# A change to a kernel

A Trainium2 kernel in raw Bass for eight cores. Each change is traced through the code before it is run; then its result is given, and at the end why.

## The kernel

This version passes the check below. Parts that the changes do not touch are left out, as marked.

~~~python
import collections
import numpy as np
import ml_dtypes
import concourse.bass as bass
import concourse.mybir as mybir
from concourse.bass_utils import run_bass_kernel_spmd
F32 = mybir.dt.float32
BF16 = mybir.dt.bfloat16
U32 = mybir.dt.uint32
U16 = mybir.dt.uint16
AF = mybir.ActivationFunctionType
ALU = mybir.AluOpType
# ... lines 13 to 32 left out
SEMS = {
# ... lines 34 to 39 left out
    "zmm": 0, "zev": 0, "tail": 0, "halo": 0, "conv": 0, "xv": 0, "gate": 0, "pmm": 0, "pp": 0,
    "turn": 0, "frac": 0, "abs": 0, "cos": 0, "val": 0, "scan": 0, "carry": 0, "sq": 0,
    "msq": 0, "pe": 0, "ln_m": 0, "rn": 0, "gr": 0, "y": 0,
    "outmm": 0, "mul1": 0, "add1": 0, "sums": 0, "var1": 0, "rstd1": 0, "norm1": 0,
# ... lines 44 to 46 left out
    "d_cs": 0, "d_wp": 2, "d_wv": 0, "proj": 0, "pev": 0, "rotmm": 0, "rt": 0, "rope": 0, "psq": 0,
    "selmm": 0, "nrm": 0, "vones": 0, "vmm": 0, "vev_v": 0, "vev_a": 0, "bnd_v": 0, "bnd_a": 0,
    "bnd_t": 0,
    "d_wm": 0, "d_af": 2, "wset": 0, "wsc": 0, "wex": 0, "wmul": 0, "wpv": 0, "wn": 0,
    "wcp": 0,
    "d_xo": 2, "d_out": 2, "d_wdT": 0, "fset": 0, "un": 0, "ev": 0, "s2": 0, "nm": 0, "red": 0,
# ... lines 53 to 56 left out
class Ctx:
# ... lines 58 to 61 left out
    def din(self, name, shape, dt=F32):
        self.H[name] = self.nc.dram_tensor(name, list(shape), dt, kind="ExternalInput").ap()
    def dout(self, name, shape, dt=F32):
        self.H[name] = self.nc.dram_tensor(name, list(shape), dt, kind="ExternalOutput").ap()
    def dtmp(self, name, shape, dt=F32):
        self.H[name] = self.nc.dram_tensor(name, list(shape), dt, kind="Internal").ap()
    def sbuf(self, name, shape, dt):
        cm = self.nc.sbuf_tensor(name, list(shape), dt)
        h = cm.__enter__()
        self.held.append(cm)
        return h
    def psum(self, name, shape):
        cm = self.nc.psum_tensor(name, list(shape), F32)
        h = cm.__enter__()
        self.held.append(cm)
# ... lines 77 to 79 left out
    def free_to(self, mark):
        while len(self.held) > mark:
            self.held.pop().__exit__(None, None, None)
    def semaphores(self):
        cms, fields = [], []
        def one(name):
            cms.append(self.nc.semaphore(name))
            return cms[-1].__enter__()
        for name, n in SEMS.items():
            fields.append([one(f"{name}{i}") for i in range(n)] if n else one(name))
        self.S = Sems(*fields)
# ... lines 91 to 173 left out
def host_l1_consts():
# ... lines 175 to 186 left out
    for hh in range(2):
        for d in range(16):
            cosf[hh * 64 + d] = np.cos(ang[d % 8])
# ... lines 190 to 264 left out
def front_sync(sy, K):
    S, H = K.S, K.H
    wv = H["L0_ffn_weight"].rearrange("(k n p) d -> k p n d", p=128, n=2)
    xv = H["x0"].rearrange("(k n p) d -> k p n d", p=128, n=2)
    def load_pair(n):
        sy.dma_start(out=K.xt[n % 3][:].rearrange("p (n d) -> p n d", n=2),
                     in_=wv[n] if n < 4 else xv[n - 4]).then_inc(S.d_xt[n % 3], 16)
# ... lines 272 to 313 left out
    it, kind = n // 2, n % 2
# ... lines 315 to 317 left out
def front_gpsimd(gp, K):
    S, H = K.S, K.H
# ... lines 320 to 331 left out
    S = K.S
    ve.tensor_scalar(out=dst, in0=src, scalar1=10.0, scalar2=None, op0=ALU.min).then_inc(S.ht_v)
    ve.wait_ge(S.ht_a, 2 * i + 1)
    ve.tensor_scalar(out=tmp, in0=dst, scalar1=1.0, scalar2=None, op0=ALU.add).then_inc(S.ht_v)
# ... lines 336 to 338 left out
    ve.scalar_tensor_tensor(out=tmp, in0=dst, scalar=-1.0, in1=tmp, op0=ALU.add,
                            op1=ALU.mult).then_inc(S.ht_v)
def half_tanh_scalar(sc, K, i, dst, tmp):
    S = K.S
    sc.wait_ge(S.ht_v, 4 * i + 1)
    sc.activation(dst, dst, AF.Exp, bias=0.0, scale=8.0).then_inc(S.ht_a)
    sc.wait_ge(S.ht_v, 4 * i + 4)
    sc.activation(dst, tmp, AF.Exp, bias=0.0, scale=0.5 * LN2).then_inc(S.ht_a)
def quant(ve, K, m, src, out, f_s, wide, early=None, late=None):
    S, c, qs = K.S, K.vc, K.qs
# ... lines 349 to 353 left out
    ve.tensor_reduce(amax, s3, AX.X, ALU.max, apply_absolute_value=True).then_inc(*c.next())
# ... lines 355 to 361 left out
        ve.tensor_scalar(out=scl, in0=scl, scalar1=0.25, scalar2=1e-30,
                         op0=ALU.mult, op1=ALU.max).then_inc(*c.next())
    else:
        ve.tensor_scalar(out=K.pwq[:], in0=amax, scalar1=0.25, scalar2=None,
                         op0=ALU.mult).then_inc(*c.next())
        ve.tensor_scalar(out=scl, in0=amax, scalar1=f_s, scalar2=1e-30,
                         op0=ALU.mult, op1=ALU.max).then_inc(*c.next())
# ... lines 369 to 380 left out
    ve.tensor_scalar(out=qc[:], in0=qc[:], scalar1=1.0, scalar2=96.0,
                     op0=ALU.max, op1=ALU.mult).then_inc(*c.next())
# ... lines 383 to 389 left out
    ve.tensor_scalar(out=q1[:], in0=q1[:], scalar1=6.0, scalar2=-6.0,
                     op0=ALU.min, op1=ALU.max).then_inc(*c.next())
# ... lines 392 to 396 left out
    S, c, fac, fb, fbh, lst = K.S, K.vc, K.fac, K.fb, K.fbh, K.lst
# ... lines 398 to 400 left out
        ve.tensor_scalar(out=L[:, 4:6], in0=L[:, 0:2], scalar1=-1.0 / D, scalar2=None,
                         op0=ALU.mult).then_inc(S.mom_v)
# ... lines 403 to 405 left out
        ve.scalar_tensor_tensor(out=L[:, 6:8], in0=L[:, 2:4], scalar=1.0 / D, in1=L[:, 6:8],
                                op0=ALU.mult, op1=ALU.subtract).then_inc(S.mom_v)
# ... lines 408 to 431 left out
    ve.tensor_scalar(out=fac[:, 3:4], in0=fac[:, 1:2], scalar1=0.25, scalar2=None, op0=ALU.mult)
# ... lines 433 to 436 left out
        ve.tensor_scalar(out=fb[r:r + 1, :], in0=fb[r:r + 1, :], scalar1=fac[r:r + 1, 2:3],
                         scalar2=None, op0=ALU.mult).then_inc(*c.next())
# ... lines 439 to 455 left out
    S, c, dv3, svec, qa = K.S, K.vc, K.dv3, K.svec, K.qa
# ... lines 457 to 462 left out
    ve.tensor_scalar(out=dv3[:, 0:3], in0=dv3[:, 0:3], scalar1=dv3[:, 3:4], scalar2=None,
                     op0=ALU.mult).then_inc(S.tw_v)
# ... lines 465 to 467 left out
    ve.tensor_scalar(out=K.dv128[:, 3:4], in0=K.dv128[:, 2:3], scalar1=-1.0, scalar2=None,
                     op0=ALU.mult)
    ve.tensor_scalar(out=K.thd[:], in0=K.thd[:], scalar1=float(1.0 / (2 * np.pi)),
                     scalar2=None, op0=ALU.mult)
    for j in range(8):
        ve.tensor_scalar(out=K.wyb[:, j * 128:(j + 1) * 128],
                         in0=K.wy_f[:, j * 128:(j + 1) * 128], scalar1=K.nsr[:, j:j + 1],
                         scalar2=None, op0=ALU.mult)
# ... lines 476 to 479 left out
    ve.tensor_scalar(out=sr_c, in0=sr_z[:, 0:T], scalar1=svec[:, 0:1], scalar2=None,
                     op0=ALU.mult).then_inc(*c.next())
    for tap in range(1, 4):
        ve.wait_ge(*c.last())
        ve.scalar_tensor_tensor(out=sr_c, in0=sr_z[:, tap:T + tap], scalar=svec[:, tap:tap + 1],
                                in1=sr_c, op0=ALU.mult, op1=ALU.add).then_inc(*c.next())
    ve.wait_ge(*c.last())
    ve.tensor_scalar(out=sr_c, in0=sr_c, scalar1=svec[:, 4:5], scalar2=svec[:, 6:7],
                     op0=ALU.add, op1=ALU.mult).then_inc(*c.next())
    ve.wait_ge(*c.last())
    ve.tensor_scalar(out=sr_c, in0=sr_c, scalar1=20.0, scalar2=-20.0, op0=ALU.min,
                     op1=ALU.max).then_inc(*c.next())
# ... lines 492 to 494 left out
    ve.scalar_tensor_tensor(out=sr_c, in0=K.negt, scalar=svec[:, 7:8], in1=sr_c, op0=ALU.mult,
                            op1=ALU.add).then_inc(S.tw_v)
# ... lines 497 to 500 left out
    ve.tensor_scalar(out=sr_d, in0=sr_d, scalar1=1e-4, scalar2=None,
                     op0=ALU.max).then_inc(*c.next())
    ve.wait_ge(*c.last())
    ve.scalar_tensor_tensor(out=sr_d, in0=sr_d, scalar=256.0 * 1e-5, in1=sr_d, op0=ALU.mult,
                            op1=ALU.mult).then_inc(*c.next())
# ... lines 506 to 510 left out
    S, lst, PS = K.S, K.lst, K.PS
# ... lines 512 to 574 left out
    sc.activation(K.sr_c, K.sr_c, AF.Exp, bias=0.0, scale=1.0).then_inc(S.tw_a)
def front_tensor(te, K):
    S, PS, xn_fm = K.S, K.PS, K.xn_fm
# ... lines 578 to 616 left out
NI = 16
def alloc_rec(K):
    K.zr = [K.sbuf(f"zr{i}", (128, W + 4), BF16) for i in TWO]
    K.ztail = K.sbuf("ztail", (128, 16 * 4), BF16)
    K.xv = [K.sbuf(f"xv{i}", (128, W), F32) for i in TWO]
    K.gate = [K.sbuf(f"gate{i}", (128, W), BF16) for i in TWO]
    K.pp = [K.sbuf(f"pp{i}", (128, W), BF16) for i in TWO]
    K.ut = K.sbuf("ut", (128, W), F32)
    K.frac = [K.sbuf(f"frac{i}", (128, W), F32) for i in TWO]
# ... lines 626 to 629 left out
    K.sq = [[K.sbuf(f"sq{r}{i}", (128, W), BF16) for i in TWO] for r in TWO]
    K.carr = K.sbuf("carr", (128, 64), F32)
    K.lst1 = K.sbuf("lst1", (128, 16 * 8), F32)
    K.rn = K.sbuf("rn", (128, W), BF16)
    K.gr = K.sbuf("gr", (128, W), BF16)
# ... lines 635 to 637 left out
    K.sums_x = [(K.sbuf("sgt", (128, D), F32), K.sbuf("xres", (128, D), F32)),
                (K.xv[0], K.xv[1]), (K.frac[0], K.frac[1])]
# ... lines 640 to 649 left out
def next_kind(s):
    it, m = divmod(s, 4)
    return m - 1 if m in (1, 2) and it + 1 < NI else None
def rec_pairs():
    order = [("z", 0), ("c", 0), ("z", 1), ("c", 1), ("p", 0)]
    for s in range(NS):
        it, m = divmod(s, 4)
        if next_kind(s) is not None:
            n = 2 * (it + 1) + next_kind(s)
            order += [("z", n), ("c", n)]
        if m == 2 and it + 1 < NI:
            order.append(("p", it + 1))
        j, q = divmod(s - 35, 4)
        if q == 0 and 0 <= j < 7:
            order.append(("o", j))
# ... lines 665 to 667 left out
def rec_gpsimd(gp, K):
    S, z = K.S, K.zr
    def halo(n):
        h, c, kind = n // 16, n // 2 % 8, n % 2
        fc = c + 8 * kind
        if n >= 2:
            gp.wait_ge(S.conv, n - 1)
        if h == 0:
            gp.memset(z[kind][:, 0:3], 0.0).then_inc(S.halo)
            gp.wait_ge(S.zev, n + 1)
            gp.tensor_copy(K.ztail[:, fc * 4:fc * 4 + 3], z[kind][:, W:W + 3]).then_inc(S.tail)
        else:
            if n == 16:
                gp.wait_ge(S.tail, 16)
            gp.tensor_copy(z[kind][:, 0:3], K.ztail[:, fc * 4:fc * 4 + 3]).then_inc(S.halo)
    def next_weight(n):
        if n + 3 < 2 * NI:
            gp.wait_ge(S.conv, n + 1)
# ... lines 686 to 690 left out
    for s in range(NS):
        it, m = divmod(s, 4)
        if next_kind(s) is not None:
            halo(2 * (it + 1) + next_kind(s))
        if s < 32:
            for r in TWO:
                ci = 2 * s + r
                gp.wait_ge(S.scan, ci + 1)
                gp.tensor_copy(K.carr[:, ci:ci + 1],
                               K.cs[r][s % 2][:, W - 1:W]).then_inc(S.carry)
        if next_kind(s) is not None:
# ... lines 702 to 705 left out
def rec_sync(sy, K):
    S = K.S
    xr = K.H["x0"].rearrange("(n p) d -> n p d", p=128)
    x1v = K.H["x1"].rearrange("(n p) d -> n p d", p=128)
    def load_x(i):
        k, last = out_place(i)
        if k:
            sy.wait_ge(S.frac, 64)
            sy.wait_ge(S.turn, 64)
            sy.wait_ge(S.abs, 64)
        if last is not None:
# ... lines 717 to 722 left out
    def turn(i):
# ... lines 724 to 729 left out
    for s in range(NS):
# ... lines 731 to 735 left out
        if q == 2 and 0 <= j < 8:
            turn(j)
# ... lines 738 to 742 left out
    for i in range(8, 18):
# ... lines 744 to 747 left out
        if i > 8:
            turn(i - 2)
# ... lines 750 to 752 left out
def rec_tensor(te, K):
    S, PS, xn_fm, wz, zr, kexp = K.S, K.PS, K.xn_fm, K.wz, K.zr, K.kexp
    order = rec_pairs()
    at = {key: i for i, key in enumerate(order)}
    freed = {"z": lambda n: (S.zev, n + 1),
             "c": lambda n: (S.gate if n % 2 else S.xv, n // 2 + 1),
             "p": lambda it: (S.pp, it + 1), "o": lambda j: (S.mul1, j + 1)}
# ... lines 760 to 775 left out
    def project_conv(n):
# ... lines 777 to 785 left out
        mm.then_inc(S.conv)
# ... lines 787 to 794 left out
    def contract(s):
        it, m = divmod(s, 4)
# ... lines 797 to 804 left out
        te.wait_ge(S.sq, s + 1)
        for r in TWO:
            for s2 in TWO:
                mm = te.matmul(K.PM[:, s2 * 512:(s2 + 1) * 512], K.bones[:],
                               K.sq[r][k][:, s2 * 512:(s2 + 1) * 512],
# ... lines 810 to 822 left out
        il = i % 8
        te.wait_ge(S.y, 8 * (i // 8) + 8)
        for s in TWO:
            for c in range(8):
                mm = te.matmul(P[:, s * 512:(s + 1) * 512],
                               y_of(K, i // 8, c)[:, il * 128:(il + 1) * 128],
                               K.wout[:, c * D + s * 512:c * D + s * 512 + 512],
                               start=(c == 0), stop=(c == 7))
        mm.then_inc(S.outmm)
    for n in TWO:
        project_z(n)
        project_conv(n)
    poly(0)
    for s in range(NS):
        it, m = divmod(s, 4)
        kind = next_kind(s)
        if kind is not None:
            project_z(2 * (it + 1) + kind)
        if s > 0:
            contract(s - 1)
        if kind is not None:
            project_conv(2 * (it + 1) + kind)
        if m == 2 and it + 1 < NI:
            poly(it + 1)
        j, q = divmod(s - 35, 4)
        if q == 0 and 0 <= j < 7:
            P = pair("o", j)
            if j == 0:
                te.wait_ge(S.d_wout, 16)
            project_out(j, P)
    contract(NS - 1)
    project_out(7, pair("o", 7))
    last = at["o", 7]
    for i in range(8, 16):
        if i >= 12:
            te.wait_ge(S.mul1, i - 3)
        elif i >= 10:
            te.wait_ge(*((S.y, 16) if i == 10 else (S.ln_m, 16)))
        else:
            was, k = order[last] if last % 2 == i % 4 else order[last - 1]
            te.wait_ge(*freed[was](k))
        project_out(i, PS[:, (i % 4) * 1024:(i % 4 + 1) * 1024])
def rec_scalar(sc, K):
    S, xv, frac, sqd = K.S, K.xv, K.frac, K.sqd
    at = {key: i for i, key in enumerate(rec_pairs())}
# ... lines 868 to 876 stand in the diff
    def conv_out(n):
        it, kind = n // 2, n % 2
        b, fc = it % 2, it % 8 + 8 * kind
# ... lines 880 to 906 stand in the diff
            sc.wait_ge(*sqd_free.pop())
        sc.activation(sqd[:], frac[k][:], AF.Abs, bias=0.0, scale=1.0).then_inc(S.abs)
# ... lines 909 to 915 stand in the diff
            sc.wait_ge(S.pe, s - 1)
        sc.wait_ge(S.scan, 2 * s + 2)
        sc.activation(K.sq[0][k][:], K.cs[0][k][:], AF.Square, bias=0.0, scale=1.0)
# ... lines 919 to 927 stand in the diff
        sc.activation(K.rn[:], sqd[:], AF.Exp, bias=0.0, scale=-0.5).then_inc(S.rn)
# ... lines 929 to 935 stand in the diff
        sc.wait_ge(*K.ac.last())
        sc.activation(sqd[:], g[:], AF.Square, bias=0.0, scale=1.0,
                      accum_out=L[:, 1:2]).then_inc(S.sums)
        sqd_free.append((S.sums, i + 1))
    def inv_std(i):
        L = K.lst1[:, i * 8:(i + 1) * 8]
        sc.wait_ge(S.var1, i + 1)
        sc.activation(L[:, 4:5], L[:, 3:4], AF.Ln, bias=K.epst[:, 0:1],
                      scale=1.0).then_inc(*K.ac.next())
        sc.wait_ge(*K.ac.last())
        sc.activation(L[:, 5:6], L[:, 4:5], AF.Exp, bias=0.0, scale=-0.5).then_inc(S.rstd1)
    for n in TWO:
        z_in(n)
        conv_out(n)
    turn(0)
    sincos(0)
    turn(1)
    for s in range(NS):
        it, m = divmod(s, 4)
        kind = next_kind(s)
        if s > 0:
            squares(s - 1)
        if m == 1 and it > 0:
            scale_of(it - 1)
            if 0 <= it - 9 < 8:
                inv_std(it - 9)
        if kind is not None:
            z_in(2 * (it + 1) + kind)
        if s + 1 < NS:
            sincos(s + 1)
        if s + 2 < NS:
            turn(s + 2)
        if kind is not None:
            conv_out(2 * (it + 1) + kind)
        j, q = divmod(s - 35, 4)
        if q == 1 and 0 <= j < 8:
            sums(j)
    squares(NS - 1)
    scale_of(NI - 1)
    sums(7)
    for i in range(8, 18):
        if i < 16:
            sums(i)
        if i < 17:
            inv_std(i - 1)
def rec_vector(ve, K):
    S, c_, PS, dv, ut, frac, xv = K.S, K.vc, K.PS, K.dv128, K.ut, K.frac, K.xv
    at = {key: i for i, key in enumerate(rec_pairs())}
    def poly(it):
        b = it % 2
        ve.wait_ge(S.xv, it + 1)
        ve.tensor_scalar(out=ut[:], in0=xv[b][:], scalar1=dv[:, 3:4], scalar2=dv[:, 1:2],
                         op0=ALU.mult, op1=ALU.add).then_inc(*c_.next())
        ve.wait_ge(*c_.last())
        ve.tensor_tensor(ut[:], xv[b][:], ut[:], ALU.mult).then_inc(*c_.next())
        ve.wait_ge(S.pmm, it + 1)
        ve.wait_ge(*c_.last())
        ve.scalar_tensor_tensor(out=K.pp[b][:], in0=ut[:], scalar=dv[:, 0:1],
                                in1=pair_of(K, at["p", it]), op0=ALU.add,
                                op1=ALU.mult).then_inc(S.pp)
    def whole(s):
        ve.wait_ge(S.turn, s + 1)
        ve.tensor_scalar(out=frac[s % 2][:], in0=frac[s % 2][:], scalar1=MAGIC, scalar2=None,
                         op0=ALU.subtract).then_inc(*c_.next())
    def rest(s, n):
        it, m = divmod(s, 4)
        c, b = it % 8, it % 2
        ve.wait_ge(S.v_chain, n)
        ve.scalar_tensor_tensor(out=frac[s % 2][:], in0=xv[b][:],
                                scalar=K.thd[:, c * 4 + m:c * 4 + m + 1], in1=frac[s % 2][:],
                                op0=ALU.mult, op1=ALU.subtract).then_inc(S.frac)
# ... lines 1007 to 1013 stand in the diff
        ve.tensor_tensor(K.vr[r][:], K.pp[it % 2][:], (K.sn if r else K.cn)[s % 2][:],
                         ALU.mult).then_inc(S.val)
# ... lines 1016 to 1048 stand in the diff
        ve.wait_ge(S.d_x[k], 16 * d_x_count(i))
        ve.wait_ge(S.mul1, i + 1)
        ve.tensor_tensor(g[:], g[:], x[:], ALU.add).then_inc(S.add1)
    def moments(i):
        L = K.lst1[:, i * 8:(i + 1) * 8]
        ve.wait_ge(S.sums, i + 1)
        ve.tensor_scalar(out=L[:, 2:3], in0=L[:, 0:1], scalar1=-1.0 / D, scalar2=None,
                         op0=ALU.mult).then_inc(*c_.next())
        ve.wait_ge(*c_.last())
        ve.tensor_tensor(L[:, 3:4], L[:, 2:3], L[:, 2:3], ALU.mult).then_inc(*c_.next())
        ve.wait_ge(*c_.last())
        ve.scalar_tensor_tensor(out=L[:, 3:4], in0=L[:, 1:2], scalar=1.0 / D, in1=L[:, 3:4],
                                op0=ALU.mult, op1=ALU.subtract).then_inc(S.var1)
    def normalize(i):
        g, L = K.sums_x[out_place(i)[0]][0], K.lst1[:, i * 8:(i + 1) * 8]
        ve.wait_ge(S.rstd1, i + 1)
        ve.tensor_scalar(out=K.g0[:, i * D:(i + 1) * D], in0=g[:], scalar1=L[:, 2:3],
                         scalar2=L[:, 5:6], op0=ALU.add, op1=ALU.mult).then_inc(S.norm1)
    poly(0)
    whole(0)
    rest(0, c_.n)
    for s in range(NS):
        it, m = divmod(s, 4)
        nxt = s + 1 < NS
        values(s, 0)
        if nxt:
            whole(s + 1)
        n = c_.n
        values(s, 1)
        if nxt:
            rest(s + 1, n)
        scan(s, 0)
        if m == 1 and it > 0:
            finish_y(it - 1)
        scan(s, 1)
        if m == 2 and it + 1 < NI:
            poly(it + 1)
        j, q = divmod(s - 35, 4)
        if q == 0 and 0 <= j < 7:
            out(j, pair_of(K, at["o", j]))
        if q == 1 and 0 <= j < 8:
            moments(j)
        if q == 2 and 0 <= j < 8:
            normalize(j)
    out(7, pair_of(K, at["o", 7]))
    finish_y(NI - 1)
# ... lines 1095 to 1137 left out
def moe_sync(sy, K):
    S, H = K.S, K.H
# ... lines 1140 to 1158 left out
def moe_gpsimd(gp, K):
    S, H = K.S, K.H
# ... lines 1161 to 1173 left out
    S, PS, X = K.S, K.PS, K.xn_fm
# ... lines 1175 to 1220 left out
    S, PS = K.S, K.PS
# ... lines 1222 to 1234 left out
    S, c, PS, um = K.S, K.vc, K.PS, K.um
# ... lines 1236 to 1286 left out
                for r in (0, 32):
                    ve.tensor_copy(b[r:r + 1, :],
                                   K.bf_f[r:r + 1, k * 1024:(k + 1) * 1024]).then_inc(*c.next())
                ve.wait_ge(*c.last())
                ve.tensor_tensor(b[32:33, :], K.bf_f[32:33, k * 1024:(k + 1) * 1024],
                                 b[32:33, :], ALU.subtract).then_inc(S.bias1)
def alloc_attn(K):
    K.A3 = K.sbuf("A3", (128, 3 * 3072), BF16)
    K.wp = [K.wgu0[:, i * 1024:(i + 1) * 1024] for i in TWO]
    K.raw = [K.wgu0[:, 2048 + i * 1024:3072 + i * 1024] for i in TWO]
def alloc_proj(K):
    K.cosf = K.sbuf("cosf", (128, T), BF16)
    K.sinf = K.sbuf("sinf", (128, T), BF16)
    K.wv = K.RK[:, 0:8192]
    K.rtt = K.sbuf("rtt", (128, 1024), BF16)
def wp_chunk(n):
    return n if n < 16 else 16 + (n - 16) // 2 + 8 * (n % 2 == 0)
def load_wp(gp, K, n):
    gp.dma_start(out=K.wp[n % 2], in_=K.H["l1_wproj"][wp_chunk(n)]).then_inc(K.S.d_wp[n % 2], 16)
def proj_gpsimd(gp, K):
    S = K.S
    gp.wait_ge(S.umm, 32)
    gp.wait_ge(S.inter, 32)
    load_wp(gp, K, 0)
    load_wp(gp, K, 1)
    gp.wait_ge(S.down, 16)
    for s in TWO:
        gp.dma_start(out=K.wv[:, s * 4096:(s + 1) * 4096],
                     in_=K.H["l1_wv"][s]).then_inc(S.d_wv, 16)
    for oc in range(16):
        gp.wait_ge(S.proj, 2 * oc + 2)
        load_wp(gp, K, oc + 2)
def proj_sync(sy, K):
    S, H = K.S, K.H
    sy.wait_ge(S.umm, 32)
    sy.wait_ge(S.inter, 32)
    sy.dma_start(out=K.cosf[:], in_=H["c_cosf"][:, :]).then_inc(S.d_cs, 16)
    sy.dma_start(out=K.sinf[:], in_=H["c_sinf"][:, :]).then_inc(S.d_cs, 16)
def value_evicted(e, K, i):
    e.wait_ge(K.S.vev_a if i % 2 else K.S.vev_v, i // 2 + 1)
def proj_tensor(te, K):
    S, PS, X = K.S, K.PS, K.xn_fm
    def project(n):
        oc, hf, b = n // 2, n % 2, n % 2
        if hf == 0:
# ... lines 1332 to 1339 stand in the diff
                mm = te.matmul(PS[:, b * 1024 + s * 512:b * 1024 + (s + 1) * 512],
                               K.wp[oc % 2][:, dc * 128:(dc + 1) * 128], X[:, o:o + 512],
                               start=(dc == 0), stop=(dc == 7))
        mm.then_inc(S.proj)
    def turn(n):
        te.wait_ge(S.pev, n + 1)
        if n > 0:
            te.wait_ge(S.rt, n)
        for s in TWO:
            mm = te.matmul(PS[:, 2048 + s * 512:2560 + s * 512], K.rot[:],
                           K.raw[n % 2][:, s * 512:(s + 1) * 512], start=True, stop=True)
        mm.then_inc(S.rotmm)
    def norm(n):
        p = n // 2 % 8
        te.wait_ge(S.psq, n + 1)
        if n > 0:
            te.wait_ge(S.nrm, n)
        for s in TWO:
            mm = te.matmul(PS[0:16, 3072 + s * 512:3584 + s * 512],
                           K.sel[:, p * 16:(p + 1) * 16], K.sqr[n % 2][:, s * 512:(s + 1) * 512],
                           start=True, stop=True)
        mm.then_inc(S.selmm)
    def projections(n0):
        for n in range(n0, n0 + 16):
            project(n)
            if n - n0 >= 2:
                norm(n - 2)
            if n - n0 >= 1:
                turn(n - 1)
        norm(n0 + 14)
        turn(n0 + 15)
        norm(n0 + 15)
    te.wait_ge(S.d_l1c, 16 * len(SMALL_L1))
    te.wait_ge(S.l1init, 1)
    te.wait_ge(S.silu1, 16)
    projections(0)
    te.wait_ge(S.d_wv, 32)
    te.wait_ge(S.bias1, 2)
    for i in range(NT):
# ... lines 1379 to 1386 stand in the diff
            for dc in range(8):
                mm = te.matmul(o, X[:, dc * T + i * 128:dc * T + (i + 1) * 128],
                               K.wv[:, s * 4096 + dc * 512:s * 4096 + (dc + 1) * 512],
                               start=False, stop=(dc == 7))
        mm.then_inc(S.vmm)
    projections(16)
    te.wait_ge(S.bnd_v, 2)
    te.matmul(PS[:, 3072:3088], K.ones16[:], K.dg16[:], start=True, stop=True).then_inc(S.bnd_t)
def rope_place(K, n):
    oc, hf = n // 2, n % 2
    dst = K.RQ if oc < 8 else K.RK
    return dst[:, (oc % 8) * T + hf * 1024:(oc % 8) * T + (hf + 1) * 1024]
def proj_scalar(sc, K):
# ... lines 1400 to 1413 stand in the diff
    def projections(n0):
        for n in range(n0, n0 + 16):
            evict(n)
            if n > n0:
                square(n - 1)
        square(n0 + 15)
    sc.wait_ge(S.d_l1c, 16 * len(SMALL_L1))
    sc.wait_ge(S.umm, 32)
    sc.wait_ge(S.inter, 32)
    projections(0)
    sc.wait_ge(S.vones, 1)
    for i in range(1, NT, 2):
        b = i % 2
        sc.wait_ge(S.vmm, i + 1)
        sc.activation(bass.AP(K.RV, i * 1040, [[NT * 1040, 128], [65, 16], [1, 64]]),
                      PS[:, b * 1024:(b + 1) * 1024].rearrange("p (h d) -> p h d", d=64),
                      AF.Identity, bias=0.0, scale=1.0).then_inc(S.vev_a)
    projections(16)
    nm = K.nmb
    sc.wait_ge(S.bnd_v, 1)
    sc.activation(nm[:, 3:4], nm[:, 2:3], AF.Ln, bias=0.0, scale=1.0).then_inc(S.bnd_a)
    sc.wait_ge(S.bnd_a, 1)
    sc.activation(nm[:, 4:5], nm[:, 3:4], AF.Exp, bias=K.ln8[:, 0:1], scale=0.5).then_inc(S.bnd_a)
def proj_vector(ve, K):
    S, PS, c = K.S, K.PS, K.vc
# ... lines 1439 to 1446 stand in the diff
        ve.tensor_tensor(raw, raw, K.cosf[:, hf * 1024:(hf + 1) * 1024],
                         ALU.mult).then_inc(*c.next())
        ve.wait_ge(*c.last())
        ve.tensor_tensor(rope_place(K, n), raw, K.rtt[:], ALU.add).then_inc(S.rope)
    def norm(n):
        p, hf = n // 2 % 8, n % 2
        col = 16 * (n // 16) + 2 * p + hf
        ve.wait_ge(S.selmm, n + 1)
        ve.tensor_reduce(K.mx[:, col:col + 1], PS[0:16, 3072:4096], AX.X, ALU.max).then_inc(S.nrm)
    def projections(n0):
        for n in range(n0, n0 + 16):
            if n - n0 >= 2:
                norm(n - 2)
            if n - n0 >= 1:
                rope(n - 1)
        norm(n0 + 14)
        rope(n0 + 15)
        norm(n0 + 15)
    ve.wait_ge(S.down, 16)
    ve.wait_ge(S.d_cs, 32)
    projections(0)
    ve.memset(bass.AP(K.RV, 64, [[NT * 1040, 128], [65, NT * 16], [1, 1]]), 1.0).then_inc(S.vones)
    for i in range(0, NT, 2):
        b = i % 2
        ve.wait_ge(S.vmm, i + 1)
        ve.tensor_copy(bass.AP(K.RV, i * 1040, [[NT * 1040, 128], [65, 16], [1, 64]]),
                       PS[:, b * 1024:(b + 1) * 1024].rearrange("p (h d) -> p h d", d=64)
                       ).then_inc(S.vev_v)
    ve.wait_ge(S.vev_a, 8)
    projections(16)
    nm = K.nmb
    ve.wait_ge(S.nrm, 32)
    ve.tensor_reduce(nm[:, 0:1], K.mx[:, 0:16], AX.X, ALU.max)
    ve.tensor_reduce(nm[:, 1:2], K.mx[:, 16:32], AX.X, ALU.max).then_inc(*c.next())
    ve.wait_ge(*c.last())
    ve.tensor_tensor(nm[:, 2:3], nm[:, 0:1], nm[:, 1:2], ALU.mult).then_inc(S.bnd_v)
    ve.wait_ge(S.bnd_a, 2)
    ve.tensor_scalar(out=K.dg16[:], in0=K.eye16[:], scalar1=nm[:, 4:5], scalar2=-1.0,
                     op0=ALU.mult, op1=ALU.mult).then_inc(S.bnd_v)
    ve.wait_ge(S.bnd_t, 1)
    ve.tensor_copy(K.negb1[:], PS[:, 3072:3088])
GROUPS = [(0, 6), (6, 12), (12, 16)]
NG = 48
def alloc_win(K):
    K.wmask = K.xn_fm[:, 15360:15360 + 864]
    K.pw = [K.sbuf(f"pw{i}", (128, 6 * 256), BF16) for i in range(3)]
    K.rw = [K.sbuf(f"rw{i}", (128, 6), F32) for i in TWO]
def a3(K, p, o):
    return (K.xn_fm, p * 3072 + o, XW) if p < 5 else (K.A3, (p - 5) * 3072 + o, 9216)
def win_sync(sy, K):
    S = K.S
    sy.dma_start(out=K.wmask, in_=K.H["c_wmask"][:, :]).then_inc(S.d_wm, 16)
    for p in range(8):
        for hf in TWO:
            sy.wait_ge(S.wcp, 4 * p + 2 * hf + 2)
            sy.dma_start_transpose(
                K.RQ[:, p * T + hf * 1024:p * T + (hf + 1) * 1024].rearrange(
                    "p (i q) -> p i q", q=128),
                K.raw[hf].rearrange("p (i q) -> p i q", q=128)).then_inc(S.d_af[hf], 16)
def win_gpsimd(gp, K):
    S = K.S
    for p in range(8):
        ten, o, w = a3(K, p, 0)
        if p > 0:
            gp.wait_ge(S.d_af[0], 16 * p)
            gp.wait_ge(S.d_af[1], 16 * p)
        gp.wait_ge(S.wn, 6 * p + 6)
        for hf in TWO:
            for r in TWO:
                gp.tensor_copy(
                    bass.AP(K.wgu0, 2048 + hf * 1024 + r * 64, [[4096, 128], [128, 8], [1, 64]]),
                    bass.AP(ten, o + hf * 1536 + r * 128, [[w, 128], [192, 8], [1, 64]])
                ).then_inc(S.wcp)
def win_tensor(te, K):
    S, PS, RK, RQ = K.S, K.PS, K.RK, K.RQ
# ... lines 1522 to 1529 stand in the diff
            mm = te.matmul(PS[:, o:o + w], RK[r:r + 64, p * T + j * 128:p * T + (j + 1) * 128],
                           RQ[r:r + 64, p * T + j * 128:p * T + j * 128 + w],
                           start=True, stop=True, tile_position=(r, 0))
        if j1 == 16:
            mm = te.matmul(PS[:, o + 128:o + 144],
                           RK[r:r + 64, p * T + 15 * 128:p * T + 16 * 128],
                           RQ[r:r + 64, p * T + 15 * 128:p * T + 15 * 128 + 16],
                           start=True, stop=True, tile_position=(r, 0))
        mm.then_inc(S.wsc)
    def values(n):
        h, (j0, j1) = n // 3, GROUPS[n % 3]
        b = n % 2
        ob = 2048 + 512 * b
        if n >= 2:
            te.wait_ge(S.wn, n - 1)
        te.wait_ge(S.wmul, n + 1)
        for j in range(j0, j1):
            o = ob + (j - j0) * 65
            mm = te.matmul(PS[:, o:o + 65],
                           K.pw[n % 3][:, (j - j0) * 256:(j - j0) * 256 + 128],
                           K.RV[:, j * 1040 + h * 65:j * 1040 + (h + 1) * 65],
                           start=True, stop=(j == 0))
            if j > 0:
                src = (K.pw[n % 3][:, (j - j0) * 256 - 128:(j - j0) * 256] if j > j0
                       else K.pw[(n - 1) % 3][:, 5 * 256 + 128:6 * 256])
                mm = te.matmul(PS[:, o:o + 65], src,
                               K.RV[:, (j - 1) * 1040 + h * 65:(j - 1) * 1040 + (h + 1) * 65],
                               start=False, stop=True)
        mm.then_inc(S.wpv)
    scores(0)
    for n in range(NG):
        if n + 1 < NG:
            scores(n + 1)
        values(n)
def win_scalar(sc, K):
    S, PS = K.S, K.PS
    sc.wait_ge(S.wset, 1)
    for n in range(NG):
        h, (j0, j1) = n // 3, GROUPS[n % 3]
        b, k = n % 2, j1 - j0
        if n >= 3:
            sc.wait_ge(S.wpv, n - 1)
        sc.wait_ge(S.wsc, n + 1)
        for c0, nb, nj in ((0, 2, 3),) if k == 6 else ((0, 1, 3), (3, 1, 1)):
            i = sc.activation(
# ... lines 1575 to 1578 left out
        i.then_inc(S.wex)
def win_vector(ve, K):
    S, PS = K.S, K.PS
    def mask(n):
# ... lines 1583 to 1585 left out
        ve.wait_ge(S.wex, n + 1)
# ... lines 1587 to 1615 left out
STEPS = ([(p, b, k2) for p in range(8) for b in (3, 2) for k2 in range(2 * b + 2)]
         + [(p, b, k2) for b in (0, 1) for p in range(8) for k2 in range(2 * b + 2)])
HALVES = {114 + 45 * j // 23: ((12, 8, 0)[j // 8] + j // 2 % 4, j % 2) for j in range(24)}
def alloc_full(K):
    K.pt = [K.sbuf(f"pt{i}", (128, 1024), BF16)[:] for i in TWO] + K.raw
    K.pt.append(K.xn_fm[:, 15360:16384])
# ... lines 1622 to 1639 left out
def full_plan():
    ring = [("u", u) for u in range(10)] + [("b", 0)]
    dense, done = [], []
    for s, (p, b, k2) in enumerate(STEPS):
        u = unit_of(s)
        if u is not None and u <= 64:
            ring.append(("u", u))
        if s in HALVES:
            ring.append(("d", len(dense)))
            dense.append(HALVES[s])
        ring += [("s", 2 * s), ("s", 2 * s + 1)]
        if u is not None and u % 8 == 1 and u > 9:
            ring.append(("b", u // 8 - 1))
        if k2 == 2 * b + 1:
            done.append((b, p))
    for i in range(8):
        for s in TWO:
            if (i, s) not in dense:
                ring.append(("d", len(dense)))
                dense.append((i, s))
    return ring, dense, done
def blocks_of(b, k2):
    blocks, o = [], 0
    for kt in (2 * k2, 2 * k2 + 1):
# ... lines 1664 to 1667 left out
        blocks.append((kt, off, w, o))
        o += w
    return blocks, o
def full_sync(sy, K):
    S, H = K.S, K.H
# ... lines 1673 to 1679 left out
            if n >= 2:
                sy.wait_ge(S.dadd, 2 * (n - 2) + 2)
            sy.dma_start(out=K.xo[n % 2], in_=x1v[i]).then_inc(S.d_xo[n % 2], 16)
        else:
            sy.wait_ge(S.dadd, j + 1)
            sy.dma_start(out=outv[i], in_=K.yo[n % 2]).then_inc(S.d_out[n % 2], 16)
    sy.wait_ge(S.d_out[0], 16 * 8)
    sy.wait_ge(S.d_out[1], 16 * 8)
def full_gpsimd(gp, K):
    S = K.S
    for n in range(16, 30):
        gp.wait_ge(S.un, 4 * (n - 16) + 4)
        load_wp(gp, K, n + 2)
    gp.wait_ge(S.un, 64)
    gp.dma_start(out=K.wdT, in_=K.H["l1_wdT"][:, :]).then_inc(S.d_wdT, 16)
def full_tensor(te, K):
    S, PS, RQ, QA, KA = K.S, K.PS, K.RQ, K.QA, K.KA
    ring, dense_order, done = full_plan()
    at = {key: i for i, key in enumerate(ring)}
    freed = {"u": lambda u: (S.red, u) if u else (S.ev, 1), "b": lambda p: (S.nb2, p + 1),
             "s": lambda n: (S.ex, n + 1), "d": lambda j: (S.dmul, j + 1)}
    def bank(kind, n):
        i = at[kind, n]
        if i >= NB:
            was, k = ring[i - NB]
            te.wait_ge(*freed[was](k))
        return (i % NB) * 1024
    def unit(u):
        n = 16 + u // 4
        o = bank("u", u)
        if u < 64:
            if u % 4 == 0:
                te.wait_ge(S.d_wp[n % 2], 16 * (n // 2 + 1))
            for dc in range(8):
                mm = te.matmul(PS[:, o:o + 512], K.wp[n % 2][:, dc * 128:(dc + 1) * 128],
                               RQ[:, dc * T + (u % 4) * 512:dc * T + (u % 4 + 1) * 512],
                               start=(dc == 0), stop=(dc == 7))
            mm.then_inc(S.un)
        if u > 0:
            te.wait_ge(S.s2, u)
            te.matmul(PS[:, o + 512:o + 1024], K.hb[:], K.sq2[(u - 1) % 2][:], start=True,
                      stop=True).then_inc(S.nm)
    def bound(p):
        o = bank("b", p)
        te.wait_ge(S.nb, p + 1)
# ... lines 1725 to 1732 stand in the diff
                a = base[r] + o
                mm = te.matmul(PS[:, a:a + w],
                               KA[64 * r:64 * r + 64, p * T + kt * 128:p * T + (kt + 1) * 128],
                               QA[64 * r:64 * r + 64,
                                  p * T + b * 512 + off:p * T + b * 512 + off + w],
                               start=True, stop=True, tile_position=(64 * r, 0))
                if last:
                    mm.then_inc(S.sc)
    def weigh(s, r):
        p, b, k2 = STEPS[s]
        ob, g = 3072 + 512 * r, (2 * s + r) % NPT
        if diagonal(s) is None:
            te.wait_ge(S.ex, 2 * s + r + 1)
        else:
            te.wait_ge(S.cm, 2 * diagonal(s) + r + 1)
        for kt, off, w, o in blocks_of(b, k2)[0]:
            ten, a, _ = a3(K, p, kt * 192 + r * 64)
            if kt == 0 and done.index((b, p)) > 0:
                te.wait_ge(S.bank, 2 * (done.index((b, p)) - 1) + r + 1)
            mm = te.matmul(PS[:, ob + off:ob + off + w], ten[:, a:a + 128],
                           K.pt[g][:, o:o + w], start=(kt == 0), stop=(kt == 4 * b + 3))
        mm.then_inc(S.pv)
    def dense(j):
        i, s = dense_order[j]
        b, c = i // 4, i % 4
        o = bank("d", j)
        if j == 0:
            te.wait_ge(S.d_wdT, 16)
        te.wait_ge(S.fin, done.index((b, 7)) + 1)
        te.matmul(PS[:, o:o + 512], K.ones64b[:], K.bdh[:, s * 512:(s + 1) * 512], start=True,
                  stop=False)
        for p in range(8):
            a = p * T + b * 512 + c * 128
            mm = te.matmul(PS[:, o:o + 512], QA[:, a:a + 128],
                           K.wdT[:, p * 1024 + s * 512:p * 1024 + (s + 1) * 512],
                           start=False, stop=(p == 7))
        mm.then_inc(S.dmm)
    for hf in TWO:
        te.wait_ge(S.d_af[hf], 16 * 8)
    te.wait_ge(S.wn, NG)
    te.wait_ge(S.fset, 1)
    for u in range(10):
        unit(u)
    bound(0)
    n = 0
    for s in range(len(STEPS)):
        u = unit_of(s)
        if u is not None and u <= 64:
            unit(u)
        if s in HALVES:
            dense(n)
            n += 1
        scores(s)
        if u is not None and u % 8 == 1 and u > 9:
            bound(u // 8 - 1)
        if s > 0:
            weigh(s - 1, 0)
            weigh(s - 1, 1)
    weigh(len(STEPS) - 1, 0)
    weigh(len(STEPS) - 1, 1)
    for j in range(n, 32):
        dense(j)
def diagonal(s):
    if not masked(s):
        return None
    return sum(masked(n) for n in range(s))
def masked(s):
    _, b, k2 = STEPS[s]
    return 2 * k2 >= 4 * b
def full_scalar(sc, K):
    S, PS = K.S, K.PS
    ring, _, done = full_plan()
# ... lines 1805 to 1811 stand in the diff
    def bound(p):
        nbt = K.nbt
        sc.wait_ge(S.nb_v, p + 1)
        sc.activation(nbt[:, 3:4], nbt[:, 2:3], AF.Ln, bias=0.0, scale=1.0).then_inc(*K.ac.next())
        sc.wait_ge(*K.ac.last())
        sc.activation(nbt[:, 4:5], nbt[:, 3:4], AF.Exp, bias=0.0, scale=0.5).then_inc(S.nb_a)
    def exps(s):
        p, b, k2 = STEPS[s]
        _, width = blocks_of(b, k2)
        for r in TWO:
            n = 2 * s + r
            o = (at["s", n] % NB) * 1024
            if n >= NPT:
                sc.wait_ge(S.pv, n - NPT + 1)
            if r == 0 and k2 == 0:
                sc.wait_ge(S.nb2, p + 1)
            sc.wait_ge(S.sc, n + 1)
            sc.activation(K.pt[n % NPT][:, 0:width], PS[:, o:o + width], AF.Exp,
                          bias=K.negb2[:, 2 * p + r:2 * p + r + 1], scale=0.125).then_inc(S.ex)
    def finish(s, r):
        p, b, _ = STEPS[s]
# ... lines 1833 to 1839 stand in the diff
                      scale=1.0).then_inc(S.bank)
        if r == 1:
            sc.wait_ge(S.bank, 2 * f + 2)
            sc.activation(K.rf[q][:], K.rf[q][:], AF.Exp, bias=0.0, scale=-1.0).then_inc(S.rx)
    sc.wait_ge(S.fset, 1)
    for k in TWO:
        sc.wait_ge(S.d_af[k], 16 * 8)
    for u in range(10):
        square(u)
        if u == 8:
            bound(0)
    for s in range(len(STEPS)):
        u = unit_of(s)
        exps(s)
        if u is not None and u < 64:
            square(u)
        if u is not None and u % 8 == 0:
            bound(u // 8 - 1)
        if s > 0 and finishes(s - 1):
            finish(s - 1, 0)
            finish(s - 1, 1)
    finish(len(STEPS) - 1, 0)
    finish(len(STEPS) - 1, 1)
def finishes(s):
    _, b, k2 = STEPS[s]
    return k2 == 2 * b + 1
def unit_place(K, u):
    p, j = divmod(u, 8)
    t = p * T + (u % 4) * 512
    return (K.KA if j < 4 else K.QA)[:, t:t + 512]
def full_vector(ve, K):
    S, PS, c = K.S, K.PS, K.vc
    nbt, nmx, hb, half2 = K.nbt, K.nmx, K.hb, K.half2
    ring, dense_order, done = full_plan()
    at = {key: i for i, key in enumerate(ring)}
    def bank(kind, n):
        return (at[kind, n] % NB) * 1024
    def unit(u):
        o = bank("u", u)
        n = 16 + u // 4
        if u < 64:
            ve.wait_ge(S.un, u + 1)
            ve.tensor_scalar(out=unit_place(K, u), in0=PS[:, o:o + 512],
                             scalar1=K.bproj[:, wp_chunk(n):wp_chunk(n) + 1], scalar2=None,
                             op0=ALU.add).then_inc(S.ev)
        if u > 0:
            k = ((u - 1) // 8 % 2) * 8 + (u - 1) % 8
            ve.wait_ge(S.nm, u)
            ve.tensor_reduce(nmx[:, k:k + 1], PS[:, o + 512:o + 1024], AX.X,
                             ALU.max).then_inc(S.red)
    def bound_1(p):
        a = (p % 2) * 8
        ve.wait_ge(S.red, 8 * p + 8)
        ve.tensor_reduce(nbt[:, 0:1], nmx[:, a:a + 4], AX.X, ALU.max)
        ve.tensor_reduce(nbt[:, 1:2], nmx[:, a + 4:a + 8], AX.X, ALU.max).then_inc(*c.next())
        ve.wait_ge(*c.last())
        ve.tensor_tensor(nbt[:, 2:3], nbt[:, 0:1], nbt[:, 1:2], ALU.mult).then_inc(S.nb_v)
        ve.wait_ge(S.nb_a, p + 1)
        ve.tensor_scalar(out=nbt[:, 6:8], in0=half2[:], scalar1=nbt[:, 4:5],
                         scalar2=-0.125 / 64.0, op0=ALU.mult, op1=ALU.mult).then_inc(S.nb)
    def bound_2(p):
        o = bank("b", p)
        ve.wait_ge(S.nb_t, p + 1)
        ve.tensor_copy(K.negb2[:, 2 * p:2 * p + 2], PS[:, o:o + 2]).then_inc(S.nb2)
    def masks(s):
        _, b, k2 = STEPS[s]
        for r in TWO:
            n = 2 * s + r
            ve.wait_ge(S.ex, n + 1)
            for _, _, _, o in blocks_of(b, k2)[0]:
                i = ve.tensor_tensor(K.pt[n % NPT][:, o:o + 128], K.pt[n % NPT][:, o:o + 128],
                                     K.cmask[:], ALU.mult)
            i.then_inc(S.cm)
    def copies(s, r):
# ... lines 1914 to 1920 stand in the diff
    def scale(f):
        b, p = done[f]
        ve.wait_ge(S.rx, f + 1)
        ve.tensor_tensor(K.QA[:, p * T + b * 512:p * T + (b + 1) * 512], K.nf[f % 2][:],
                         K.rf[f % 2][:], ALU.mult).then_inc(S.fin)
    def dense(j):
        i, s = dense_order[j]
        n = j // 2
        y, x, o = K.yo[n % 2], K.xo[n % 2], bank("d", j)
        if n >= 2 and s == 0:
            ve.wait_ge(S.d_out[n % 2], 16 * (n // 2))
        if j == 0:
            ve.wait_ge(S.un, 64)
        ve.wait_ge(S.dmm, j + 1)
        ve.tensor_tensor(y[:, s * 512:(s + 1) * 512], PS[:, o:o + 512],
                         K.g0[:, i * D + s * 512:i * D + (s + 1) * 512], ALU.mult).then_inc(S.dmul)
        if s == 0:
            ve.wait_ge(S.d_xo[n % 2], 16 * (n // 2 + 1))
        ve.wait_ge(S.dmul, j + 1)
        ve.tensor_tensor(y[:, s * 512:(s + 1) * 512], y[:, s * 512:(s + 1) * 512],
                         x[:, s * 512:(s + 1) * 512], ALU.add).then_inc(S.dadd)
    for k in TWO:
        ve.wait_ge(S.d_af[k], 16 * 8)
    ve.wait_ge(S.wpv, NG)
    ve.memset(hb[:], 0.0)
    ve.memset(half2[:], 0.0).then_inc(*c.next())
    ve.wait_ge(*c.last())
    for r in TWO:
        ve.memset(half2[r * 64:r * 64 + 64, r:r + 1], 1.0)
        ve.memset(hb[r * 64:r * 64 + 64, r * 64:r * 64 + 64], 1.0)
    ve.memset(K.onesf, 1.0).then_inc(S.fset)
    for u in range(10):
        unit(u)
        if u == 8:
            bound_1(0)
    bound_2(0)
    n = 0
    for s in range(len(STEPS)):
        u = unit_of(s)
        if u is not None and u <= 64:
            unit(u)
        if s in HALVES:
            dense(n)
            n += 1
        if masked(s):
# ... lines 1966 to 1968 left out
        if u is not None and u % 8 == 0:
            bound_1(u // 8 - 1)
        if u is not None and u % 8 == 1 and u > 9:
# ... lines 1972 to 2097 left out
def kernel(**inputs):
# ... lines 2099 to 2107 left out
    for c in range(8):
        m = dict(base)
        m["x0"] = np.ascontiguousarray(x[c])
        in_maps.append(m)
# ... lines 2112 to 2114 left out
~~~

## The check

Each version is built for the chip and then run in the instruction-level simulator with its race detector on. The run must end, and the outputs must be finite and agree with the reference within bounds. A version can fail by a data race, a semaphore race, a deadlock, NaN or inf, wrong values, a read of memory that it has not written, or a refusal by the build. The simulator fills memory that was never written with NaN and refuses most reads of bytes that still belong to an earlier tile.

## Change 1, to the kernel above

~~~diff
--- before.py
+++ after.py
@@ -868,9 +868,8 @@
     sqd_free = []
     def z_in(n):
         z = K.zr[n % 2]
-        if n >= 2:
-            sc.wait_ge(S.conv, n - 1)
-            sc.wait_ge(S.tail, min(n - 1, 16))
+        if 2 <= n <= 17:
+            sc.wait_ge(S.tail, n - 1)
         sc.wait_ge(S.zmm, n + 1)
         sc.activation(z[:, 3:W + 3], pair_of(K, at["z", n]), AF.Identity, bias=0.0,
                       scale=1.0).then_inc(S.zev)
@@ -880,27 +879,20 @@
         bias = K.bconv[:, fc:fc + 1]
         P = pair_of(K, at["c", n])
         if kind == 0:
-            if it >= 2:
-                sc.wait_ge(S.frac, 4 * (it - 1))
             sc.wait_ge(S.conv, n + 1)
             sc.activation(xv[b][:], P, AF.Identity, bias=bias, scale=1.0).then_inc(S.xv)
         else:
-            if it >= 2:
-                sc.wait_ge(S.gr, it - 1)
             sc.wait_ge(S.conv, n + 1)
             sc.activation(K.gate[b][:], P, AF.Silu, bias=bias, scale=1.0).then_inc(S.gate)
     def turn(s):
         it, m = divmod(s, 4)
         c, b = it % 8, it % 2
-        sc.wait_ge(S.xv, it + 1)
-        if s >= 2:
-            sc.wait_ge(S.abs, s - 1)
+        if m == 0:
+            sc.wait_ge(S.xv, it + 1)
         sc.activation(frac[s % 2][:], xv[b][:], AF.Identity, bias=K.magic[:, 0:1],
                       scale=K.thd[:, c * 4 + m:c * 4 + m + 1]).then_inc(S.turn)
     def sincos(s):
         k = s % 2
-        if s >= 2:
-            sc.wait_ge(S.val, 2 * (s - 2) + 2)
         sc.wait_ge(S.frac, s + 1)
         sc.activation(K.sn[k][:], frac[k][:], AF.Sin, bias=0.0, scale=TWO_PI)
         if sqd_free:
@@ -909,7 +901,6 @@
         sc.wait_ge(S.abs, s + 1)
         sc.activation(K.cn[k][:], sqd[:], AF.Sin, bias=K.halfpi[:, 0:1],
                       scale=-TWO_PI).then_inc(S.cos)
-        sqd_free.append((S.cos, s + 1))
     def squares(s):
         k = s % 2
         if s >= 2:
@@ -919,9 +910,7 @@
         sc.activation(K.sq[1][k][:], K.cs[1][k][:], AF.Square, bias=0.0,
                       scale=1.0).then_inc(S.sq)
     def scale_of(it):
-        if it > 0:
-            sc.wait_ge(S.gr, it)
-        sc.wait_ge(*sqd_free.pop())
+        sqd_free.clear()
         sc.wait_ge(S.msq, it + 1)
         sc.activation(sqd[:], K.PM, AF.Ln, bias=0.0, scale=1.0 / 256.0).then_inc(S.ln_m)
         sc.wait_ge(S.ln_m, it + 1)
@@ -929,7 +918,8 @@
         sqd_free.append((S.rn, it + 1))
     def sums(i):
         g, L = K.sums_x[out_place(i)[0]][0], K.lst1[:, i * 8:(i + 1) * 8]
-        sc.wait_ge(*sqd_free.pop())
+        if sqd_free:
+            sc.wait_ge(*sqd_free.pop())
         sc.wait_ge(S.add1, i + 1)
         sc.activation(sqd[:], g[:], AF.Identity, bias=0.0, scale=1.0,
                       accum_out=L[:, 0:1]).then_inc(*K.ac.next())
@@ -1007,7 +997,8 @@
     def values(s, r):
         it = s // 4
         if r == 0:
-            ve.wait_ge(S.pp, it + 1)
+            if s % 4 == 0:
+                ve.wait_ge(S.pp, it + 1)
             ve.wait_ge(S.cos, s + 1)
         if s > 0:
             ve.wait_ge(S.scan, 2 * s - 1 + r)
@@ -1016,33 +1007,25 @@
     def scan(s, r):
         k = s % 2
         ci = 2 * (s % 32) + r
-        if s >= 2:
-            ve.wait_ge(S.pe, s - 1)
-            ve.wait_ge(S.sq, s - 1)
-            ve.wait_ge(S.carry, min(2 * (s - 2) + 2, 64))
+        if 2 <= s < 34 and r == 0:
+            ve.wait_ge(S.carry, 2 * (s - 2) + 2)
         ve.wait_ge(S.val, 2 * s + r + 1)
         ve.tensor_tensor_scan(K.cs[r][k][:], K.vr[r][:], K.vr[r][:],
                               0.0 if s < 32 else K.carr[:, ci:ci + 1], ALU.add,
                               ALU.bypass).then_inc(S.scan)
     def finish_y(it):
         h, c, b = it // 8, it % 8, it % 2
-        ve.wait_ge(S.gate, it + 1)
         ve.wait_ge(S.rn, it + 1)
         ve.tensor_tensor(K.gr[:], K.gate[b][:], K.rn[:], ALU.mult).then_inc(S.gr)
         if h == 1 and c > 1:
             ve.wait_ge(S.d_tp[(c - 2) % 4], 16 * ((c - 2) // 4 + 1))
-        ve.wait_ge(S.pe, 4 * it + 4)
         ve.wait_ge(S.gr, it + 1)
         ve.tensor_tensor(y_of(K, h, c), K.PY, K.gr[:], ALU.mult).then_inc(S.y)
     def out(i, P):
         k, last = out_place(i)
         g, x = K.sums_x[k]
-        if k:
-            ve.wait_ge(S.turn, 64)
-            ve.wait_ge(S.abs, 64)
         if last is not None:
             ve.wait_ge(S.d_x1[k], 16 * (d_x_count(i) - 1))
-            ve.wait_ge(S.sums, last + 1)
             ve.wait_ge(S.norm1, last + 1)
         ve.wait_ge(S.outmm, i + 1)
         ve.tensor_tensor(g[:], P, K.g0[:, i * D:(i + 1) * D], ALU.mult).then_inc(S.mul1)
@@ -1332,8 +1315,6 @@
             te.wait_ge(S.d_wp[oc % 2], 16 * (oc // 2 + 1))
         if n in (16, 17):
             value_evicted(te, K, n - 2)
-        elif n >= 2:
-            te.wait_ge(S.pev, n - 1)
         for s in TWO:
             for dc in range(8):
                 o = dc * T + hf * 1024 + s * 512
@@ -1379,8 +1360,6 @@
         b = i % 2
         if i >= 2:
             value_evicted(te, K, i - 2)
-        else:
-            te.wait_ge(S.pev, 15 + i)
         for s in TWO:
             o = PS[:, b * 1024 + s * 512:b * 1024 + (s + 1) * 512]
             te.matmul(o, K.ones64b[:], K.bvh[:, s * 512:(s + 1) * 512], start=True, stop=False)
@@ -1400,14 +1379,10 @@
     S, PS = K.S, K.PS
     def evict(n):
         b = n % 2
-        if n >= 2:
-            sc.wait_ge(S.rope, n - 1)
         sc.wait_ge(S.proj, n + 1)
         sc.activation(K.raw[b], PS[:, b * 1024:(b + 1) * 1024], AF.Identity,
                       bias=K.bproj[:, n // 2:n // 2 + 1], scale=1.0).then_inc(S.pev)
     def square(n):
-        if n >= 2:
-            sc.wait_ge(S.selmm, n - 1)
         sc.wait_ge(S.rope, n + 1)
         sc.activation(K.sqr[n % 2][:], rope_place(K, n), AF.Square, bias=0.0,
                       scale=1.0).then_inc(S.psq)
@@ -1439,8 +1414,6 @@
     def rope(n):
         hf, b = n % 2, n % 2
         raw = K.raw[b]
-        if n > 0:
-            ve.wait_ge(S.rope, n)
         ve.wait_ge(S.rotmm, n + 1)
         ve.tensor_tensor(K.rtt[:], PS[:, 2048:3072], K.sinf[:, hf * 1024:(hf + 1) * 1024],
                          ALU.mult).then_inc(S.rt)
@@ -1522,8 +1495,6 @@
     def scores(n):
         h, (j0, j1) = n // 3, GROUPS[n % 3]
         p, r, b = h // 2, (h % 2) * 64, n % 2
-        if n >= 2:
-            te.wait_ge(S.wex, n - 1)
         for j in range(j0, j1):
             w = 144 if j < 15 else 128
             o = b * 1024 + ((j - j0) // 3) * 512 + ((j - j0) % 3) * 144
@@ -1725,8 +1696,6 @@
         te.matmul(PS[:, o:o + 2], K.onesf, K.nbt[:, 6:8], start=True, stop=True).then_inc(S.nb_t)
     def scores(s):
         p, b, k2 = STEPS[s]
-        if k2 == 0:
-            te.wait_ge(S.ev, 8 * p + 8)
         base = [bank("s", 2 * s), bank("s", 2 * s + 1)]
         for last, (kt, off, w, o) in enumerate(blocks_of(b, k2)[0]):
             for r in TWO:
@@ -1805,7 +1774,7 @@
     at = {key: i for i, key in enumerate(ring)}
     def square(u):
         dst = unit_place(K, u)
-        if u >= 2:
+        if 2 <= u < 10:
             sc.wait_ge(S.nm, u - 1)
         sc.wait_ge(S.ev, u + 1)
         sc.activation(K.sq2[u % 2][:], dst, AF.Square, bias=0.0, scale=1.0).then_inc(S.s2)
@@ -1833,7 +1802,7 @@
         f = done.index((b, p))
         q, ob = f % 2, 3072 + 512 * r
         n0, d0 = (0, 64) if r == 0 else (64, 0)
-        if f >= 2:
+        if f >= 2 and r == 0:
             sc.wait_ge(S.fin, f - 1)
         sc.wait_ge(S.nfc, 2 * f + r + 1)
         sc.activation(K.rf[q][n0:n0 + 64, :], PS[d0:d0 + 64, ob:ob + 512], AF.Ln, bias=0.0,
@@ -1914,7 +1883,7 @@
         p, b, _ = STEPS[s]
         f = done.index((b, p))
         n0, ob = 64 * r, 3072 + 512 * r
-        if f >= 2:
+        if f >= 2 and r == 0:
             ve.wait_ge(S.fin, f - 1)
         ve.wait_ge(S.pv, 2 * s + r + 1)
         ve.tensor_copy(K.nf[f % 2][n0:n0 + 64, :], PS[n0:n0 + 64, ob:ob + 512]).then_inc(S.nfc)
~~~

### Trace

1. The hunks, in order.
- `z_in`: drops `conv`; keeps `tail` for 2 <= n <= 17 (buffer zr).
- `conv_out`: drops `frac` and `gr` (xv, gate). `turn`: `xv` wait only at m == 0, drops `abs` (frac). `sincos`: drops `val` (sn, cn) and the `cos` entry in `sqd_free`.
- `scale_of`: drops `gr` (rn) and the pop, clears the list (sqd). `sums`: pop becomes conditional.
- `values`: `pp` only at s % 4 == 0. `scan`: drops `pe` and `sq`; `carry` only for r == 0 and 2 <= s < 34 (cs). `finish_y`: drops `gate`, `pe`. `out`: drops `turn`, `abs`, `sums`.
- Projection: drops `pev` (PS), `rope` (raw, rtt), `selmm` (sqr). Window `scores`: drops `wex`.
- Full attention: `scores` drops `ev`; `square` keeps `nm` for 2 <= u < 10; `finish` and `copies` wait on `fin` for r == 0 only.
- No operand or allocation changes.

2. `z_in`. Does z_in(n) overwrite zr before project_conv(n-2) has read it? `zmm` n+1 comes from project_z(n), issued behind project_conv(n-2) on the PE (n=2: c0 precedes z2). The Trainium skill, in its TensorE page, states that MATMULs complete in program order, so `zmm` >= 3 implies `conv` >= 1. `tail` ends at 16 and n=17 waits for 16, so n=18 needs no more. Closed.

3. `conv_out`. xv[b] for it=2 is written in scalar iteration s=5; sincos(6) before it waited `frac` >= 7, above the old 4. Gate for it=2 is written at s=6; squares(5) waited `scan` >= 12, and vector scan(5,1) stands behind finish_y(0), so `gr` >= 1. Later trips shift by four. Closed.

4. `turn` and `sincos`. turn(2) follows sincos(0), which itself waits `abs` >= 1. For m = 1..3 the xv of that iteration was waited for at m = 0. sincos(2) overwrites sn[0]; `frac` >= 3 comes from rest(2), behind both values(1,·) and hence values(0,·) on the vector queue. The last, sincos(63), has `frac` 64 from vector iteration 62. Closed.

5. sqd. Abs of sincos(s+1) follows `frac` s+2, whose rest(s+1) stands behind values(s,0), which waited `cos` s+1. In scale_of at s=5, Ln can follow the Sin of sincos(5) with only the ScalarE queue between them; at s=37 it also follows the Square of sums(0). These are a read then a write, and two writes, on one engine; the Trainium skill calls ScalarE's queue strict FIFO. No value of the overwritten scratch is needed afterwards. Low suspicion remains.
rn: scale_of(1) at s=9 follows squares(8), `scan` >= 18, past finish_y(0) in vector iteration 5.

6. `scan`, the scalar and Pool readers. scan(2,0) overwrites cs[0][0], last read by squares(0), the carry copies and possibly the PE. Old waits at s=2: `pe` >= 1, `sq` >= 1, `carry` >= 2. Now `carry` >= 2 and `val` >= 5 remain. values(2,0) waited `cos` >= 3; sincos(2) runs in scalar iteration 1, after squares(0). The reads of squares(0) are therefore finished. The carry for r=1 is covered by the r=0 wait, which counts both copies; from s=34 all 64 copies were awaited at s=33. These two close.

7. `scan`, the PE reader. What now implies `pe` >= 1, that is contract(0), before scan(2,0)? contract's opening lines 797 to 804 and the lines 810 to 822 are left out, so the read of cs is not printed. The removed wait in the writer of cs, and PY needing a source before finish_y, point to contract reading `K.cs[r][k]`.
PE iteration 1 is project_z(2), contract(0), project_conv(2). Signals later than contract(0) are `pe` 1, `conv` 3, then iteration 2's `zmm` 4.
- Through `cos` 3: scalar iteration 1 does squares(0) (no `pe` wait), z_in(2) with `zmm` 3, which precedes contract(0), then sincos(2). conv_out(2), which would wait `conv` 3, stands after sincos(2) and turn(3).
- Through whole(3): `turn` 4 is turn(3), before conv_out(2).
- Through `carry` 2: Pool's copies for s=0 follow scan(0,·) only; nothing from iteration 1 of the PE enters.
- Through `pp`: poly(0) was long before; vector poly(1) comes after scan(2,1).
So no path remains.

8. Step 7 at other trips. scan(s) needs contract(s-2), in PE iteration s-1. squares(s-2), the latest squares behind `cos` s+1, waits only `pe` s-3, which is contract(s-4). At s=3 vector poly(1), behind `pmm` 2, was issued after contract(1), so m=3 closes. At s=5, scan(5,0) needs contract(3); finish_y(0) runs after scan(5,0). At s=6 contract(4) is unproved as well. Late out(j) calls cover only some m=0 trips. At s=63 poly no longer runs, so m=3 opens too. The gap recurs all along the loop.

9. `finish_y`, `values`, `out`. `rn` it+1 comes after `msq`; if that is itself after the whole contract on the PE, `pe` on PY is implied. Gate is written by conv_out before scale_of on the same queue. `pp` holds for four steps. `norm1` chains back through `rstd1` and `var1` to `sums`; whole(63) and `cos` 64 give `turn` and `abs` 64. Closed, but for the condition on `finish_y`.

10. Projection. project(2) follows turn(0), `pev` 1; values i=0,1 follow turn(15), `pev` 16. evict(2) follows square(0), `rope` 1; evict(17) follows square(15), `rope` 16. square(n) gets `rope` n+1 behind norm(n-1), which waited `selmm` n. rope(n) is behind norm(n-1), hence `psq` n and square(n-1)'s `rope` n. All hold.

11. Window and full attention. scores(2) follows values(0), `wmul` 1, whose mask waited `wex` 1. For the full scores of pair p, PE unit(8p+8) waits `s2` 8p+8, and square(8p+7) waited `ev` 8p+8; scalar's bound(p) sits at that same u, after an exps that must precede exps of pair p, so the unit precedes scores. `square`: `ev` u+1 stands behind unit(u-1)'s `nm` wait. `finish` r=1 inherits r=0's wait, and `copies` likewise if called in r order, a call in left-out lines.

12. Most removals are implied by another chain. The exception is `pe` in `scan`: the vector engine can rewrite cs while contract(s-2) still has no order before it, from s=2 onward. This does not depend on timing for a detector of ordering; wrong values would only appear on slow PE schedules. Removing waits adds no cycle. The reservation is the unprinted cs read in contract. The forecast is an unordered read and write of cs.

Verdict before the run: it fails with a data race (chance of passing: 14 in 100).

### Result

The version failed with a data race.

~~~text
RaceCondition: Single-core race (core 0)
WRITE(cs00) without proper synchronization with prior op READ(cs00) which is PE instruction #394, but this WRITE is only synchronized with PE instructions through #387.
Prior Instruction I-842 :  PE Matmult out=[dt.float32@PS_set+2048:[[4096, 128], [1, 512]]] in=[dt.bfloat16@cs00_set:[[1024, 128], [1, 512]], dt.bfloat16@wyb_set:[[1024, 128], [1, 128]]] start_tensor_calc=True stop_tensor_calc=False tile_size=(128, 128) tile_position=(0, 0) 
Current Instruction I-9951 : DVE TensorScalarPtr out=[dt.bfloat16@cs00_set:[[1024, 128], [1, 1024]]] in=[dt.bfloat16@vr0_set:[[1024, 128], [1, 1024]], 0, dt.bfloat16@vr0_set:[[1024, 128], [1, 1024]]] op0=AluOpType.add reverse0=False op1=AluOpType.bypass reverse1=False apply_transpose=False is_tensor_scalar_addr=False is_scalar_tensor_tensor=True is_tensor_tensor_scan=True negate_second_output=False  update:S[scan]++1
~~~

## Trying a fix

Step 7 found it: the DVE scan I-9951 writes cs00, while the READ by Matmult I-842, PE #394, is unordered past #387. `scan` needs `pe` >= s - 1 back, once per pair. `sqd_free.clear()` likewise leaves Square then Ln on sqd without completion order; a conditional pop supplies it.

~~~diff
--- before.py
+++ after.py
@@ -911,5 +911,6 @@
                       scale=1.0).then_inc(S.sq)
     def scale_of(it):
-        sqd_free.clear()
+        if sqd_free:
+            sc.wait_ge(*sqd_free.pop())
         sc.wait_ge(S.msq, it + 1)
         sc.activation(sqd[:], K.PM, AF.Ln, bias=0.0, scale=1.0 / 256.0).then_inc(S.ln_m)
@@ -1008,4 +1009,6 @@
         k = s % 2
         ci = 2 * (s % 32) + r
+        if s >= 2 and r == 0:
+            ve.wait_ge(S.pe, s - 1)
         if 2 <= s < 34 and r == 0:
             ve.wait_ge(S.carry, 2 * (s - 2) + 2)
~~~

`pe` s - 1 marks contract(s - 2) finished, so both cs buffers of that parity are free; r = 1 follows on the same queue. The base had this wait, so no deadlock is expected. The pop awaits only earlier ScalarE increments, and the list holds at most one entry. The other removals keep printed chains. What remains is the left-out code: the order inside contract behind `msq`, `out_place`, and the callers of `copies`. Chance of passing: 85 in 100.

The patched version failed with a data race.

~~~text
RaceCondition: Single-core race (core 0)
WRITE(sqd) without proper synchronization with prior op READ(sqd) which is Activation instruction #144, but this WRITE is only synchronized with Activation instructions through #143.
Prior Instruction I-13480 : ACT Activation out=[dt.bfloat16@cn1_set:[[1024, 128], [1, 1024]]] in=[dt.float32@sqd_set:[[1024, 128], [1, 1024]], dt.float32@halfpi_set:[[1, 128], [1, 1]], -6.283185307179586, 0] func=ActivationFunctionType.Sin  update:S[cos]++1
Current Instruction I-13487 : ACT Activation out=[dt.float32@sqd_set:[[1024, 128], [1, 1024]]] in=[dt.float32@PS_set+3072:[[4096, 128], [1, 1024]], 0, 0.00390625, 0] func=ActivationFunctionType.Ln  update:S[ln_m]++1
~~~

### A second try, on top of the first

The cs00 fault is gone, and one that it hid now shows; the first patch fell short on sqd. The conditional pop has nothing to pop, because the change also removed `sqd_free.append((S.cos, s + 1))`. READ #144 is the cn1 Sin of sincos, the prior I-13480; the current I-13487 is the Ln of `scale_of`, known only through #143. At s = 5, sincos(5), called in iteration 4, reads sqd; squares(4) and `msq` wait for nothing after that Sin. Queue order on ScalarE does not satisfy the detector, so step 5 was wrong there. Later Abs writes are covered through `frac`, but Ln is not, and sums(0) at s = 36, behind sincos(37), has the same gap. Recording `cos` s + 1 after each Sin supplies both.

~~~diff
--- before.py
+++ after.py
@@ -902,4 +902,5 @@
         sc.activation(K.cn[k][:], sqd[:], AF.Sin, bias=K.halfpi[:, 0:1],
                       scale=-TWO_PI).then_inc(S.cos)
+        sqd_free.append((S.cos, s + 1))
     def squares(s):
         k = s % 2
~~~

Every user of sqd now pops one entry and records its own last use, as in the base, so the list never exceeds one entry and each wait is on an earlier ScalarE increment. The other removals were rechecked for reuse on one engine: frac has `abs`, rtt has the chain through `selmm` and `psq`, vr keeps `scan`, rf and nf keep `fin`. The left-out part of contract, `out_place` and the callers of `copies` remain a risk. Chance of passing: 84 in 100.

The patched version passed the check.

The run confirms that the patched version, which was not run on a chip, passes the check. The two waits it restores cure both reported races. It gives up the part of the change that removed the `cos` entry; the pop in sincos is redundant where `frac` covers the Abs. The pop that replaced `clear()` was not tested alone, and the hunk on `sums` is now inert. The first try's "The other removals keep printed chains" was false for sqd. "Every user of sqd now pops one entry" misses sincos(0), which finds the list empty.

## Why change 1 failed

The rule comes from the Trainium skill's architecture page and the first message: engines run independently, so a write after another engine's read needs a semaphore path. In the original kernel `ve.wait_ge(S.pe, s - 1)` gave `scan` that path for the PE's read; one wait at r == 0 also serves r == 1, which follows on the same queue.

The second fault has its own rule, which the second message shows: the check also asks for a known completion when an engine rewrites a buffer that it has itself read. Queue order on ScalarE alone is not counted. In the original kernel the `cos` entry in `sqd_free`, popped by `scale_of` and `sums`, gave it.

On a chip the missing `pe` wait could return wrong values: if the PE lags, contract(s-2) reads values of scan(s). Neither fault was run on a chip. For sqd, the Trainium skill's strict FIFO on ScalarE gives queue order, and no run shows whether a chip would go wrong there.

The trace in hindsight. Step 7 decided the first outcome, and step 8 rightly showed that the gap recurs with exceptions, such as s = 3, which `pmm` 2 covers. The phrase "from s=2 onward" in step 12 must be read with those exceptions.

Step 5 raised sqd and then answered with ScalarE's queue order; the second message refutes that for this check. Step 12 is wrong in the same way when it calls `pe` in `scan` the one exception.

Step 7 inferred the `cs` read from contract lines that are left out; the first message confirms it. Step 9 also rests on hidden lines of contract for "itself after the whole contract on the PE", and step 11 partly on the hidden `unit_of`. The passing run reports no race at either, but it does not print those lines.

To carry over. When waits are thinned before a write to a reused buffer, list every engine that reads or writes it, the writing engine included, and find for each a remaining signal or drain that proves the read or write complete. Here `carry` and the ScalarE chain covered two readers of cs, but not the PE, and for sqd queue order stood in for a signal that the check requires.
